# A change to a kernel

A Trainium2 kernel in raw Bass for eight cores. Each change is traced through the code before it is run; then its result is given, and at the end why.

## The inputs

From the reference program:

~~~python
kernel_name = 'mk_macaron_d1_jaxref_4096_70c49c'
~~~

The reference program's inputs, by name, type and shape, before any split over the cores:

~~~text
L0_attn_x: float32 [2, 4096, 4096]
L0_attn_Wq: float32 [4096, 4096]
L0_attn_Wk: float32 [128, 4096]
L0_attn_Wv: float32 [128, 4096]
L0_attn_Wo: float32 [4096, 4096]
L0_ffn_W_base: float32 [4096, 4096]
L0_ffn_b_base: float32 [4096]
L0_ffn_W_router: float32 [8, 4096]
L0_ffn_A: float32 [8, 16, 4096]
L0_ffn_B: float32 [8, 4096, 16]
~~~

## The kernel

This version passes the check below. Parts that the changes do not touch are left out, as marked.

~~~python
import numpy as np
import concourse.bass as bass
import concourse.mybir as mybir
from concourse.bass_utils import run_bass_kernel_spmd
from contextlib import ExitStack
F32 = mybir.dt.float32
BF16 = mybir.dt.bfloat16
AX = mybir.AxisListType
ALU = mybir.AluOpType
ACT = mybir.ActivationFunctionType
D = 4096
NC = 32
# ... lines 13 to 17 left out
SCALE = 1.0 / float(np.sqrt(128.0))
EPS = 1e-5
AW = 56784
def resh(ap, shape):
    names = [chr(97 + i) for i in range(len(shape))]
    return ap.rearrange("p (" + " ".join(names) + ") -> p " + " ".join(names),
                        **{n: s for n, s in zip(names, shape)})
class Region:
    def __init__(self, t, off, words):
        self.t, self.off, self.end = t, off, off + words
    def f32(self, words, shape=None):
        o = self.off
        self.off += words
        assert self.off <= self.end, (self.off, self.end)
        ap = self.t[:, o:o + words]
        return resh(ap, shape) if shape else ap
    def bf16(self, n, shape=None):
        ap = self.f32((n + 1) // 2).bitcast(BF16)
        return resh(ap, shape) if shape else ap
    def sub(self, words):
        o = self.off
        self.off += words
        assert self.off <= self.end, (self.off, self.end)
        return Region(self.t, o, words)
    def again(self):
        return Region(self.t, self.off, self.end - self.off)
# ... lines 44 to 50 stand in the diff
    wo_h = dt("wo", [NC, 128, D])
    wk_h = dt("wk", [128, D])
    wv_h = dt("wv", [128, D])
    wa_h = dt("wa", [128, D])
    wr_h = dt("wr", [128, NC * 8])
# ... lines 56 to 68 left out
    PS = E(nc.psum_tensor("PS", [128, 4096], F32))
    bank = lambda b: PS[:, b * 512:(b + 1) * 512]
    bankh = lambda b: PS[:, b * 512:(b + 1) * 512].bitcast(BF16)
    tk = lambda t: slice(t * 512, (t + 1) * 512)
    root = Region(arena, 0, AW)
    cst = root.sub(1488)
    XCR = [root.sub(8192) for _ in range(3)]
    OR = root.sub(16384)
    WR = [root.sub(2048) for _ in range(3)]
    SGR = root.sub(4096)
    KVR = root.sub(4096)
    xc = [r.again().bf16(NC * 512, (NC, 512)) for r in XCR]
    wring = [r.bf16(NC * 128, (NC, 128)) for r in WR]
    stg_r = SGR.again()
    stg = [stg_r.f32(2048) for _ in range(2)]
    idb = cst.bf16(128)
    onesb = cst.bf16(128)
    onesf = cst.f32(128)
    one1 = cst.f32(1)
    eps1 = cst.f32(1)
    eps4 = cst.f32(1)
    bh = cst.f32(NC)
# ... lines 91 to 93 left out
    eyef = cst.f32(128)
# ... lines 95 to 98 left out
    msk = cst.f32(32, (4, 8))
    m1 = cst.f32(4)
    m2 = cst.f32(4)
    dm = cst.f32(4)
    p1 = cst.f32(4)
# ... lines 104 to 130 stand in the diff
    OT = OR.again().bf16(2 * H * 512, (2, H, 512))
    x1r = XCR[1].again()
    f2 = dict(ar=x1r.bf16(NC * 136, (NC, 136)), bb=x1r.bf16(D),
              xs=[x1r.f32(512) for _ in range(4)], tmp=[x1r.f32(512) for _ in range(2)],
              hw=x1r.bf16(OWN))
    kv2 = KVR.again()
    f2.update(acc1=kv2.f32(1024), acc2=kv2.f32(1024), sqs=[kv2.f32(512) for _ in range(2)],
              rh=kv2.f32(1024))
    FF = {"f1": f1, "wo": f2, "f2": f2}
# ... lines 140 to 152 left out
    x2v = XCR[2].again().f32(8192)
    xbuf = [KVR.again().f32(4096), x2v[:, 0:4096], x2v[:, 4096:8192], SGR.again().f32(4096)]
    up0 = XCR[0].again().f32(8192)
    x2s = [up0[:, 4096 + k * 1024:4096 + (k + 1) * 1024] for k in range(4)]
    x2s += [x2v[:, k * 1024:(k + 1) * 1024] for k in range(8)]
# ... lines 158 to 170 stand in the diff
    C = {n: 0 for n in NAMES}
    def up(name, key, by=1):
        C[name] += by
        T[name, key] = C[name]
        return S[name], by
# ... lines 176 to 182 stand in the diff
    HALF = {key: m for m, key in enumerate(halves)}
    def half_src(key):
        k, hf = key
        cols = slice(hf * 2048, (hf + 1) * 2048)
        if k in ("wa", "wa2"):
# ... lines 188 to 201 left out
    def half_dst(key):
        k, hf = key
# ... lines 204 to 221 left out
    EV = [("f1",) + p for p in order1] + [("wo",) + p for p in ordero] + [("f2",) + p for p in order2]
# ... lines 223 to 232 left out
    for of in range(32):
        tile_last[of] = ("mk", ("f1", of, 2 if of < 29 else 1))
        tile_last[TO + of] = ("mout", ("wo", of, 1))
        tile_last[TF + of] = ("mk", ("f2", of, 1))
    tile_last[TK] = ("mkv", (1, 0))
# ... lines 238 to 248 stand in the diff
    for n in range(48):
        x1_after.append([])
        while nx < 48 and nx - (8 if nx < 36 else 4) <= n:
            x1_after[n].append(nx)
            nx += 1
# ... lines 254 to 286 left out
    def sync(sy):
        sy.dma_start(out=eyef, in_=eye_h).then_inc(*up("cst", 0, 16))
        sy.dma_start(out=bh, in_=bb_h).then_inc(*up("cst", 1, 16))
        sy.dma_start(out=vmf, in_=vm_h).then_inc(*up("cst", 2, 16))
        sy.dma_start(out=a01, in_=a01_h).then_inc(*up("cst", 3, 16))
        sy.dma_start(out=rst, in_=wr_h).then_inc(*up("cst", 4, 16))
        def half(*key):
            m = HALF[key]
# ... lines 295 to 313 stand in the diff
            stage, of, t = EV[n]
            k = n % 4
            if stage == "wo" and n - 96 < 4:
                sy.wait_ge(*at("mq", NU - 1))
            elif n >= 4:
                sy.wait_ge(*at("st%d" % k, n - 4))
                before, before_of, _ = EV[n - 4]
                if before != "f2":
                    sy.wait_ge(*at("sq", n - 4))
                    if before_of < 29:
                        sy.wait_ge(*at("acc", ("a1", n - 4)))
            if stage == "f2":
                m = EN["wo", of, t]
                sy.wait_ge(*at("st%d" % (m % 4), m))
            src = {"f1": xr_h, "wo": x1h, "f2": x2h}[stage]
            sy.dma_start(out=FF[stage]["xs"][k], in_=src[t, of]).then_inc(*up("xs%d" % k, n, 16))
        def x1_load(n):
            t, c = x1_seq[n]
            k = x1_slot[n]
            earlier = [j for j in range(n) if x1_slot[j] == k]
            if earlier:
                sy.wait_ge(*at(c1(earlier[-1]), earlier[-1]))
            for of in (c, c + 1):
                m = EN["f1", of, t]
# ... lines 338 to 377 stand in the diff
        for of in range(3, 29):
            if of + 3 < 32:
                tile(of + 3)
            for t in range(3):
                residual(n)
# ... lines 383 to 405 left out
        def table(t, j, earlier):
            sy.wait_ge(*at("mk", ("f1", 31, 1)))
            if earlier is not None:
                sy.wait_ge(*at("tables", (earlier, 1)))
            sy.dma_start(out=csr[2 * j], in_=cos_h[t]).then_inc(*up("cs%d" % j, (t, 0), 16))
            sy.dma_start(out=csr[2 * j + 1], in_=sin_h[t]).then_inc(*up("cs%d" % j, (t, 1), 16))
# ... lines 412 to 426 left out
        def x2_load(n):
            t, c = x2_seq[n]
            k = x2_slot[n]
            if n >= 20:
                sy.wait_ge(*at(c2(n - 8), n - 8))
# ... lines 432 to 452 left out
        for of in range(1, 29):
# ... lines 454 to 501 left out
        for of in range(3, 32):
            if of > 3 and of + 3 < 32:
                tile(TF + of + 3)
            for t in range(2):
                if (of, t) != (3, 0):
                    residual(n)
                    n += 1
            if of == 3:
                tile(TF + 6)
# ... lines 511 to 525 stand in the diff
            f = FF[stage]
            xs = f["xs"][n % 4]
            dst = {"f1": x1h, "wo": x2h, "f2": out_h}[stage]
            q.wait_ge(*at("evac", n))
            q.dma_start(out=dst[t, of], in_=xs).then_inc(*up("st%d" % (n % 4), n, 16))
            if sums:
                a1 = f["acc1"][:, tk(t)]
                a2 = f["acc2"][:, tk(t)]
                if (stage, t) in last_sum:
                    q.wait_ge(*at("acc", ("a2", last_sum[stage, t])))
                q.tensor_tensor(a1, a1, xs, ALU.add).then_inc(*up("acc", ("a1", n)))
# ... lines 537 to 554 stand in the diff
        def center1(first, count):
            for n in range(first, first + count):
                if n % 4 == 3:
                    t, c = x1_seq[n]
                    q.wait_ge(*at("rg%d" % x1_slot[n], n))
                    q.wait_ge(*at("meanback", ("f1", t)))
                    q.wait_ge(*at("mk", ("f1", 31, t)))
                    q.tensor_tensor(xc[t][:, c:c + 2, :], resh(ring4[x1_slot[n]], (2, 512)),
                                    f1["acc1"][:, tk(t)].unsqueeze(1).broadcast_to([128, 2, 512]),
                                    ALU.subtract).then_inc(*up("c1p", n))
# ... lines 565 to 580 left out
        for u in range(NU):
# ... lines 582 to 584 left out
            q.tensor_tensor(qrb[u % 2], rt1[u % 2], rt2[u % 2], ALU.add).then_inc(*up("qadd", u))
        q.wait_ge(*at("acczero", "wo"))
        q.drain()
        store("wo", 0, 0)
        store("wo", 0, 1)
        for of in range(1, 29):
            for t in range(2):
                store("wo", of, t)
        def center2(first, count):
            for n in range(first, first + count):
                if n % 4 == 3:
# ... lines 596 to 604 left out
                    q.tensor_tensor(xc3[t][:, c:c + 2, :], resh(x2s[x2_slot[n]], (2, 512)),
                                    f2["acc1"][:, tk(t)].unsqueeze(1).broadcast_to([128, 2, 512]),
                                    ALU.subtract).then_inc(*up("c2p", n))
# ... lines 608 to 617 left out
        for of, t in order2:
# ... lines 619 to 621 left out
    def scalar(a):
        def cast(*key, parts=1, behind=None):
            m = HALF[key]
            k, hf = key
            if behind is not None:
                a.wait_ge(*behind)
            a.wait_ge(*at("stg%d" % (m % 2), m))
            if not isinstance(k, str) and k >= 3 and hf == 0:
                a.wait_ge(*at(*tile_last[k - 3]))
            src, dst = resh(stg[m % 2], (16, 128)), half_dst(key)
            n = 16 // parts
            for j in range(parts - 1):
                a.activation(dst[:, j * n:(j + 1) * n, :], src[:, j * n:(j + 1) * n, :], ACT.Copy)
            a.activation(dst[:, 16 - n:16, :], src[:, 16 - n:16, :], ACT.Copy).then_inc(*up("cast", m))
# ... lines 636 to 663 stand in the diff
        def sq(stage, of, t):
            n = EN[stage, of, t]
            f = FF[stage]
            a.wait_ge(*at("evac", n))
            if stage == "wo" and n - 96 < 2:
                a.wait_ge(*at("acczero", "wo"))
            elif n >= 2:
                a.wait_ge(*at("acc", ("a2", n - 2)))
            a.activation(f["sqs"][n % 2], f["xs"][n % 4], ACT.Square).then_inc(*up("sq", n))
        def late(stage, of, t):
# ... lines 674 to 676 left out
            a.wait_ge(*at("evac", n))
            ps, po, pt = EV[n - 2]
            if po < 29:
                a.wait_ge(*at("acc", ("a2", n - 2)))
            else:
                a.wait_ge(*at("mstat", (ps, pt, po - 29)))
            a.activation(s[:, 0:512], f["xs"][n % 4], ACT.Copy)
            a.activation(s[:, 512:1024], f["xs"][n % 4], ACT.Square).then_inc(*up("sq", n))
        def stat(stage, t, mb):
            f = FF[stage]
# ... lines 687 to 727 stand in the diff
            for t in range(3):
                sq("f1", of, t)
        tile(31)
        late("f1", 29, 2)
# ... lines 732 to 744 left out
        def rs1(t):
            a2 = f1["acc2"][:, tk(t)]
            a.wait_ge(*at("varback", ("f1", t)))
            a.activation(a2, a2, ACT.Ln, bias=eps1, scale=1.0).then_inc(*up("ln", ("f1", t)))
            a.wait_ge(*at("ln", ("f1", t)))
            a.activation(a2, a2, ACT.Exp, scale=-0.5).then_inc(*up("rs1", t))
# ... lines 751 to 755 left out
        def ocopy(u):
# ... lines 757 to 763 left out
            a.activation(OT[:, u % 2, u // 2, :], bankh(7)[:, 0:512], ACT.Copy).then_inc(*up("ocopy", u))
        def sigmoid(u, k):
# ... lines 766 to 768 left out
            a.activation(sgb[u % 2][:, k * 512:(k + 1) * 512], bank(sc_bank(u, k)), ACT.Sigmoid,
                         scale=SCALE).then_inc(*up("sig", (u, k)))
# ... lines 771 to 783 left out
        for of in range(1, 29):
# ... lines 785 to 809 left out
        def rs2(t):
            rh = f2["rh"][:, tk(t)]
            a.wait_ge(*at("varback", ("wo", t)))
            a.activation(rh, f2["acc2"][:, tk(t)], ACT.Ln, bias=eps4, scale=4.0).then_inc(*up("ln", ("wo", t)))
            a.wait_ge(*at("ln", ("wo", t)))
            a.activation(rh, rh, ACT.Exp, scale=-0.5).then_inc(*up("rs1", ("wo", t)))
# ... lines 816 to 824 left out
        for of in range(3, 30):
            if of > 3:
                tile(TF + of + 2)
            if of == 3:
                tile(TF + 5)
    def vector(v):
        v.memset(onesb, 1.0 / D)
# ... lines 832 to 852 stand in the diff
            v.wait_ge(*at("mlow", (stage, t, 3)))
            v.tensor_copy(ltm, arv[:, :, 128:136])
            v.drain()
            v.reduce_max(m1, ltm, axis=AX.X)
            v.drain()
            v.tensor_tensor(eq1, ltm, b8(m1), ALU.is_equal)
            v.drain()
            v.scalar_tensor_tensor(msk, eq1, -1e30, ltm, ALU.mult, ALU.add)
            v.drain()
# ... lines 862 to 871 stand in the diff
            v.drain()
            v.tensor_tensor(eq1, eq1, eq2, ALU.add)
            v.drain()
            h4 = resh(hwt, (4, 8, 16))
            if (stage, t) != ("f1", 0):
                v.wait_ge(*at("mhwt", (stage, t - 1) if t > 0 else ("f1", 2)))
            for p in range(3):
                v.tensor_tensor(h4[:, p], resh(arv[:, p, 0:128], (8, 16)),
                                eq1[:, p, :].unsqueeze(2).broadcast_to([128, 8, 16]), ALU.mult)
            v.tensor_tensor(h4[:, 3], resh(arv[:, 3, 0:128], (8, 16)),
                            eq1[:, 3, :].unsqueeze(2).broadcast_to([128, 8, 16]),
                            ALU.mult).then_inc(*up("hwt", (stage, t)))
        def evac(stage, of, t):
            key = (stage, of, t)
            n = EN[key]
            f = FF[stage]
            xs = f["xs"][n % 4]
            b = bank(bank_of(key))
            v.wait_ge(*at("mout", key))
# ... lines 891 to 898 stand in the diff
                v.scalar_tensor_tensor(xs, b, bh[:, of:of + 1], xs, ALU.add, ALU.add).then_inc(*up("evac", n))
        def varback(stage, t, sb):
            a2 = FF[stage]["acc2"][:, tk(t)]
# ... lines 902 to 920 stand in the diff
        def center1(first, count):
            for n in range(first, first + count):
                if n % 4 != 3:
                    t, c = x1_seq[n]
                    v.wait_ge(*at("rg%d" % x1_slot[n], n))
                    if n % 16 == 0:
                        v.wait_ge(*at("meanback", ("f1", t)))
                        v.wait_ge(*at("mk", ("f1", 31, t)))
                    v.tensor_tensor(xc[t][:, c:c + 2, :], resh(ring4[x1_slot[n]], (2, 512)),
                                    bank(MB[t][0]).unsqueeze(1).broadcast_to([128, 2, 512]),
                                    ALU.subtract).then_inc(*up("c1v", n))
# ... lines 932 to 948 left out
        def tables(t, j):
            a2 = f1["acc2"][:, tk(t)]
            v.wait_ge(*at("cs%d" % j, (t, 1)))
            v.wait_ge(*at("rs1", t))
            v.tensor_tensor(tab[t][0], csr[2 * j], a2, ALU.mult)
            v.tensor_tensor(tab[t][1], csr[2 * j + 1], a2, ALU.mult).then_inc(*up("tables", (t, 1)))
            v.drain()
# ... lines 956 to 959 left out
        def keys(t):
# ... lines 961 to 964 left out
            rotate(bank(kv_bank[t][0]), tab[t], f1["tmp"][0], f1["tmp"][1]).then_inc(*up("kvhalf", (t, 0)))
            v.drain()
            v.tensor_tensor(krb[:, tk(t)], f1["tmp"][0], f1["tmp"][1], ALU.add).then_inc(*up("krope", t))
        def values(t):
            j = t % 2
            v.wait_ge(*at("mkv", (t, 1)))
            if t == 2:
                v.wait_ge(*at("mstat", ("f1", 1, 2)))
# ... lines 973 to 1008 left out
        def combine(u, p):
# ... lines 1010 to 1031 left out
            v.scalar_tensor_tensor(ob, U[:, 260:388], sm[:, 5:6], r2,
                                   ALU.mult, ALU.add).then_inc(*up("comb", (u, p)))
# ... lines 1034 to 1041 left out
        v.memset(f2["acc2"], 0.0).then_inc(*up("acczero", "wo"))
        for of, t in ordero[:58]:
            evac("wo", of, t)
        def center2(first, count):
            for n in range(first, first + count):
                if n % 4 != 3:
# ... lines 1048 to 1055 left out
                    v.tensor_tensor(xc3[t][:, c:c + 2, :], resh(x2s[x2_slot[n]], (2, 512)),
                                    bank(MB2[t][0]).unsqueeze(1).broadcast_to([128, 2, 512]),
                                    ALU.subtract).then_inc(*up("c2v", n))
# ... lines 1059 to 1074 left out
        for of in range(3):
            evac("f2", of, 0)
        gating("f2", 1)
        for of, t in order2[3:]:
            evac("f2", of, t)
    def tensor(t_):
        pe = t_
        def weights(k, c):
            if c == 0:
# ... lines 1084 to 1105 stand in the diff
                    pe.wait_ge(*at("hwcopy", ("f1", t - 1)))
                if t > 0 and p == 2:
                    pe.wait_ge(*at("hwt", ("f1", t - 1)))
            else:
                if t == 0 and p == 0:
                    pe.wait_ge(*at("cast", HALF[("bs2", 1)]))
                    pe.wait_ge(*at("varback", ("wo", 0)))
                if t == 0 and p == 2:
                    pe.wait_ge(*at("varback", ("wo", 1)))
                if t == 1 and p == 0:
                    pe.wait_ge(*at("hwcopy", ("f2", 0)))
# ... lines 1117 to 1147 stand in the diff
                pe.transpose(bankh(4)[:, p * 128:(p + 1) * 128], hwt[:, p * 128:(p + 1) * 128], idb)
            pe.transpose(bankh(4)[:, 384:512], hwt[:, 384:512], idb).then_inc(*up("mhwt", (stage, t)))
        def products(key, xct, k, between=None, stop=False, last=True):
            w = wring[k % 3]
            b = bank(bank_of(key))
            prior = before_in_bank(key)
            if prior is not None:
                pe.wait_ge(*at("evac", EN[prior]))
            for c in range(NC):
                weights(k, c)
                mm = pe.matmul(b, w[:, c, :], xct[:, c, :], start=(c == 0), stop=(stop and c == NC - 1))
                if c == NC - 1:
                    mm.then_inc(*up("mout" if stop else "mk", key))
                if between is not None:
                    between(c)
        def bias(key):
            stage, of, t = key
            f = FF[stage]
            if of < 3:
                pe.wait_ge(*at("hwcopy", (stage, t)))
            pe.matmul(bank(bank_of(key)), f["bb"][:, of * 128:(of + 1) * 128], f["hw"][:, tk(t)], start=False,
                      stop=True).then_inc(*up("mout", key))
        def stat(stage, t, n, mb, sb):
            f = FF[stage]
            if n == 0:
                last = EN[stage, 28, t]
                pe.wait_ge(*at("acc", ("a2", last)))
                pe.matmul(bank(mb), onesf, f["acc1"][:, tk(t)], start=True, stop=False)
                pe.matmul(bank(sb), onesf, f["acc2"][:, tk(t)], start=True, stop=False)
            m = EN[stage, 29 + n, t]
            s = f["sqs"][m % 2].bitcast(BF16)
            pe.wait_ge(*at("sq", m))
# ... lines 1180 to 1209 stand in the diff
                bias(("f1", of, t))
        def stat1(t, n):
# ... lines 1212 to 1219 stand in the diff
            return between
        def stat11(c):
            if c == 18:
                pe.wait_ge(*at("c1v", 14))
                pe.wait_ge(*at("varback", ("f1", 2)))
                stat("f1", 1, 0, *MB[1])
        def group1(of, t, between=None):
# ... lines 1227 to 1237 left out
        def keyval(t, which, between=None):
# ... lines 1239 to 1241 left out
            if (t, which) == (2, 0):
                pe.wait_ge(*at("evac", EN["f1", 30, 0]))
            if (t, which) == (2, 1):
                pe.wait_ge(*at("evac", EN["f1", 29, 1]))
            if (t, which) == (0, 0):
                pe.wait_ge(*at("evac", EN["f1", 30, 1]))
            if (t, which) == (0, 1):
                pe.wait_ge(*at("evac", EN["f1", 31, 1]))
# ... lines 1250 to 1283 left out
        def queries(u, between=None):
            h, hf = u // 2, u % 2
# ... lines 1286 to 1362 left out
        def last_head(t):
            pe.wait_ge(*at("ocopy", NU - 2 + t))
            pe.matmul(bank(t), wring[TO % 3][:, 31, :], OT[:, t, 31, :], start=False,
                      stop=True).then_inc(*up("mout", ("wo", 0, t)))
# ... lines 1367 to 1378 left out
        for of in range(1, 29):
# ... lines 1380 to 1399 left out
            return run
        def group2(of, t, between=None):
            products(("f2", of, t), xc3[t], TF + of, between)
        group2(0, 0, centred(0, stat2(1, 2)))
# ... lines 1404 to 1410 stand in the diff
        for of in range(3):
# ... lines 1412 to 1418 stand in the diff
        group2(3, 0)
        bias(("f2", 3, 0))
        for of in range(3):
            bias(("f2", of, 1))
        for of in range(3, 32):
# ... lines 1424 to 1453 left out
def kernel(L0_attn_x, L0_attn_Wq, L0_attn_Wk, L0_attn_Wv, L0_attn_Wo,
           L0_ffn_W_base, L0_ffn_b_base, L0_ffn_W_router, L0_ffn_A, L0_ffn_B):
    x = np.asarray(L0_attn_x, np.float32)
    B, S, _ = x.shape
    f = lambda a: np.asarray(a, np.float32)
    wr = f(L0_ffn_W_router)
    shared = dict(
        wb=_tiles(f(L0_ffn_W_base)),
        wq=_tiles(f(L0_attn_Wq)),
        wo=_tiles(f(L0_attn_Wo)),
        wk=_tiles(f(L0_attn_Wk))[0],
        wv=_tiles(f(L0_attn_Wv))[0],
        wa=_tiles(f(L0_ffn_A).reshape(128, D))[0],
        wr=np.ascontiguousarray(wr.reshape(8, NC, 128).transpose(2, 1, 0)).reshape(128, NC * 8),
        bs=np.ascontiguousarray(np.transpose(f(L0_ffn_B), (0, 2, 1)).reshape(128, D)),
# ... lines 1469 to 1474 left out
    for c in range(8):
# ... lines 1476 to 1482 left out
        xs = xe[perm]
# ... lines 1484 to 1492 left out
        for qch in range(8):
            a1[:, qch] = lin[np.arange(128) + (qch % 2) * 128]
        a0 = (np.float32(1.0) - a1).astype(np.float32)
        if qc == 0:
            a0[:, 0:2] = 0.0
# ... lines 1498 to 1504 stand in the diff
            a01=np.ascontiguousarray(np.stack([a0, a1], axis=2).reshape(128, 16)),
            vm=np.ascontiguousarray(np.broadcast_to(valid, (128, NKC))))
        in_maps.append(m)
    res = run_bass_kernel_spmd(nc, in_maps, core_ids=list(range(8)))
# ... lines 1509 to 1516 left out
~~~

## The check

Each version is built for the chip and then run in the instruction-level simulator with its race detector on. The run must end, and the outputs must be finite and agree with the reference within bounds. A version can fail by a data race, a semaphore race, a deadlock, NaN or inf, wrong values, a read of memory that it has not written, or a refusal by the build. The simulator fills memory that was never written with NaN and refuses most reads of bytes that still belong to an earlier tile.

## Change 1, to the kernel above

~~~diff
--- before.py
+++ after.py
@@ -44,7 +44,7 @@
 def program(T):
     nc = bass.Bass("TRN2", target_bir_lowering=False, dynamic_dma_scratch_size=2048)
     dt = lambda n, s, d=F32, k="ExternalInput": nc.dram_tensor(n, s, d, kind=k).ap()
-    xp_h = dt("xp", [12, 128, NC * 128])
+    xp_h = dt("xp", [12, 128, D])
     xr_h = dt("xr", [3, NC, 128, 512])
     wb_h = dt("wb", [NC, 128, D])
     wq_h = dt("wq", [NC, 128, D])
@@ -104,27 +104,28 @@
     p2 = cst.f32(4)
     rcol = cst.f32(4)
     hwt = cst.bf16(512)
-    msb = [cst.f32(128) for _ in range(2)]
+    stats = [cst.f32(48, (8, 6)) for _ in range(2)]
+    meanvar = [cst.f32(2) for _ in range(2)]
+    std = [cst.f32(1) for _ in range(2)]
+    rstd = [cst.f32(1) for _ in range(2)]
     o1 = OR.again()
     ring_r = o1.sub(4736)
     ring4 = [ring_r.again().f32(4096)[:, k * 1024:(k + 1) * 1024] for k in range(4)]
     ring4 += [KVR.again().f32(4096)[:, k * 1024:(k + 1) * 1024] for k in range(4)]
     f_ar = ring_r.bf16(NC * 136, (NC, 136))
-    f_sq = ring_r.bf16(NC * 128, (NC, 128))
-    f_hs = ring_r.f32(512)
+    xnt = [ring_r.bf16(D)]
     f1 = dict(ar=f_ar, acc1=o1.f32(1536), acc2=o1.f32(1536))
     bbr = o1.sub(2048)
     f1["bb"] = bbr.again().bf16(D)
     csr = [bbr.f32(512) for _ in range(4)]
     hwr = o1.sub(768)
     f1["hw"] = hwr.bf16(EXT)
-    rhr = o1.sub(1536)
-    f1["rh"] = rhr.again().f32(1536)
-    tabh = [rhr.f32(512) for _ in range(2)]
+    tpr = o1.sub(2048)
+    xnt.append(tpr.again().bf16(D))
+    tabh = [tpr.f32(512) for _ in range(2)]
+    f1["tmp"] = [tpr.f32(512) for _ in range(2)]
     xsr = o1.sub(2048)
     f1["xs"] = [xsr.f32(512) for _ in range(4)]
-    tmr = o1.sub(1024)
-    f1["tmp"] = [tmr.f32(512) for _ in range(2)]
     sqr = o1.sub(1024)
     f1["sqs"] = [sqr.again().f32(1024)[:, k * 512:(k + 1) * 512] for k in range(2)]
     vTb = [sqr.bf16(512) for _ in range(2)]
@@ -158,13 +159,13 @@
     upo = OR.again().f32(8192)
     x2s += [upo[:, k * 1024:(k + 1) * 1024] for k in range(8)]
     xc3 = [xc[0], xc[2]]
-    NAMES = ["cst", "setup", "idb", "router", "cast", "mean", "square", "sqrt", "pcopy", "hwcopy", "acczero",
-             "center", "rstd", "dmul", "gate", "hwt", "evac", "hsum", "acc",
-             "mmean", "mlow", "mvar", "mrcol", "mhwt", "mk", "mout", "mstat",
+    NAMES = ["cst", "setup", "cast", "rcopy", "pcopy", "hwcopy", "acczero",
+             "moments", "sqrt", "normed", "turned", "mturn", "dmul", "hwt", "evac", "acc",
+             "mlow", "mrcol", "mhwt", "mk", "mout", "mstat",
              "sq", "meanback", "varback", "ln", "rs1", "tables", "kvhalf", "krope", "vmul", "vdone",
              "mkv", "mvt", "c1v", "c1p", "mq", "rope", "qadd", "msc", "sig", "mav", "comb", "mtr", "ocopy",
              "c2v", "c2p"]
-    NAMES += ["stg%d" % k for k in range(2)] + ["xp%d" % k for k in range(4)]
+    NAMES += ["stg%d" % k for k in range(2)] + ["xa%d" % k for k in range(4)] + ["xb%d" % k for k in range(4)]
     NAMES += ["xs%d" % k for k in range(4)] + ["st%d" % k for k in range(4)]
     NAMES += ["rg%d" % k for k in range(8)] + ["ry%d" % k for k in range(20)] + ["cs%d" % k for k in range(2)]
     S = {n: E(nc.semaphore("s_" + n)) for n in NAMES}
@@ -176,7 +177,7 @@
     def at(name, key):
         return S[name], T.get((name, key), 1)
     TK, TV, TQ, TO, TF = 32, 33, 34, 66, 98
-    halves = [("wa", 0), ("wa", 1)] + [(k, hf) for k in range(3) for hf in range(2)] + [("bs", 0), ("bs", 1)]
+    halves = [(0, 0), (0, 1), (1, 0), (1, 1), ("wa", 0), ("wa", 1), (2, 0), (2, 1), ("bs", 0), ("bs", 1)]
     halves += [(k, hf) for k in range(3, TO + 7) for hf in range(2)] + [("wa2", 0), ("wa2", 1)]
     halves += [(TO + 7, 0), (TO + 7, 1), ("bs2", 0), ("bs2", 1)]
     halves += [(k, hf) for k in range(TO + 8, TF + 32) for hf in range(2)]
@@ -238,11 +239,7 @@
     tile_last[TV] = ("mkv", (1, 1))
     for h in range(H):
         tile_last[TQ + h] = ("mq", 2 * h + 1)
-    xslot = [i % 3 if i < 8 else (0, 3)[i % 2] for i in range(12)]
-    xp_after = {0: 3, 1: 4, 2: 5, 3: 6, 4: 7, 5: 9, 6: 8, 8: 10, 9: 11}
-    b6_seq = [("mean", i) for i in range(5)] + [("rc", 0)] + [("mean", i) for i in range(5, 9)]
-    b6_seq += [("rc", 1)] + [("mean", i) for i in range(9, 12)] + [("rc", 2), ("rc", 3), ("rc", 4)]
-    b6_before = dict(zip(b6_seq[1:], b6_seq))
+    xslot = [0, 1, 2, 0, 1, 2, 0, 1, 2, 0, 3, 0]
     x1_seq = [(t, c) for t in (2, 0, 1) for c in range(0, NC, 2)]
     x1_slot = [n % 8 if n < 32 else n % 4 for n in range(48)]
     x1_after, nx = [], 8
@@ -295,19 +292,20 @@
             if m >= 2:
                 sy.wait_ge(*at("cast", m - 2))
             if m in (10, 11):
-                sy.wait_ge(*at("center", 11))
+                sy.wait_ge(*at("normed", 10))
             sy.dma_start(out=stg[m % 2], in_=half_src(key)).then_inc(*up("stg%d" % (m % 2), m, 16))
         def tile(k):
             half(k, 0)
             half(k, 1)
         def piece(i):
             k = xslot[i]
-            if i == 9:
+            if i == 10:
                 sy.wait_ge(*at("cast", HALF[("bs", 1)]))
             earlier = [j for j in range(i) if xslot[j] == k]
             if earlier:
-                sy.wait_ge(*at("center", earlier[-1]))
-            sy.dma_start(out=xbuf[k], in_=xp_h[i]).then_inc(*up("xp%d" % k, i, 16))
+                sy.wait_ge(*at("normed", earlier[-1]))
+            sy.dma_start(out=xbuf[k][:, 0:2048], in_=xp_h[i][:, 0:2048]).then_inc(*up("xa%d" % k, i, 16))
+            sy.dma_start(out=xbuf[k][:, 2048:4096], in_=xp_h[i][:, 2048:4096]).then_inc(*up("xb%d" % k, i, 16))
         def residual(n):
             if n >= len(EV):
                 return
@@ -338,40 +336,36 @@
                 sy.wait_ge(*at("st%d" % (m % 4), m))
             if n < 8:
                 sy.wait_ge(*at("hwcopy", ("f1", 2)))
-                sy.wait_ge(*at("mvar", 11))
-                sy.wait_ge(*at("mmean", 11))
-                sy.wait_ge(*at("center", 10))
+                sy.wait_ge(*at("mturn", (10, 3)))
+                sy.wait_ge(*at("normed", 11))
             sy.dma_start(out=resh(ring4[k], (2, 512)), in_=x1h[t, c:c + 2].rearrange("c p n -> p c n")
                          ).then_inc(*up("rg%d" % k, n, 16))
         def x1_loads_behind(first, count):
             for n in range(first, first + count):
                 for m in x1_after[n]:
                     x1_load(m)
-        piece(0)
+        for i in range(4):
+            piece(i)
+        tile(0)
+        tile(1)
         half("wa", 0)
         half("wa", 1)
-        piece(1)
-        piece(2)
-        tile(0)
-        piece(3)
-        tile(1)
-        piece(4)
         tile(2)
-        piece(5)
+        for i in range(4, 8):
+            piece(i)
         half("bs", 0)
         half("bs", 1)
-        piece(6)
         for n in range(4):
             residual(n)
-        for i in (4, 5, 6):
-            piece(xp_after[i])
-        for n in range(4, 7):
-            residual(n)
-        for i in (8, 9):
-            piece(xp_after[i])
-        for n in range(7, 13):
+        for i in range(8, 12):
+            piece(i)
+            if i > 8:
+                residual(i - 5)
+        for n in range(7, 10):
             residual(n)
         tile(3)
+        for n in range(10, 13):
+            residual(n)
         tile(4)
         tile(5)
         n = 13
@@ -511,15 +505,6 @@
     def gpsimd(q):
         q.wait_ge(*at("acczero", "f1"))
         q.drain()
-        def hsum(i):
-            x = xbuf[xslot[i]]
-            q.wait_ge(*at("xp%d" % xslot[i], i))
-            if i > 0:
-                q.wait_ge(*at("mmean", i - 1))
-            q.tensor_tensor(f_hs, x[:, 0:512], x[:, 512:1024], ALU.add).then_inc(*up("hsum", (i, 1)))
-            for k in range(2, 8):
-                q.wait_ge(*at("hsum", (i, k - 1)))
-                q.tensor_tensor(f_hs, f_hs, x[:, k * 512:(k + 1) * 512], ALU.add).then_inc(*up("hsum", (i, k)))
         last_sum = {}
         def store(stage, of, t, sums=True):
             n = EN[stage, of, t]
@@ -537,18 +522,9 @@
                 q.wait_ge(*at("sq", n))
                 q.tensor_tensor(a2, a2, f["sqs"][n % 2], ALU.add).then_inc(*up("acc", ("a2", n)))
                 last_sum[stage, t] = n
-        for i in range(5):
-            hsum(i)
-        for i in (5, 6, 7):
-            hsum(i)
-        for of in range(3):
-            store("f1", of, 0)
-        for i in (8, 9, 10, 11):
-            hsum(i)
-        for of in range(3):
-            store("f1", of, 1)
-        for of in range(3):
-            store("f1", of, 2)
+        for t in range(3):
+            for of in range(3):
+                store("f1", of, t)
         for of in range(3, 29):
             for t in range(3):
                 store("f1", of, t)
@@ -636,28 +612,24 @@
         def tile(k, parts=1):
             cast(k, 0, parts=parts)
             cast(k, 1, parts=parts)
-        def mean(i):
-            a.wait_ge(*at("mmean", i))
-            if i >= 2:
-                a.wait_ge(*at("center", i - 2))
-            a.activation(msb[i % 2], bank(6)[:, 0:128], ACT.Copy).then_inc(*up("mean", ("mean", i)))
-        def square(i):
+        def deviation(i):
+            a.wait_ge(*at("moments", i))
+            a.activation(std[i % 2], meanvar[i % 2][:, 1:2], ACT.Sqrt, bias=eps4, scale=4.0).then_inc(*up("sqrt", i))
+        def turned(i):
             t, p = i // 4, i % 4
-            a.wait_ge(*at("center", i))
-            if i > 0:
-                a.wait_ge(*at("mvar", i - 1))
-            a.activation(f_sq, xc[t][:, :, p * 128:(p + 1) * 128], ACT.Square).then_inc(*up("square", i))
+            for g in range(4):
+                a.wait_ge(*at("mturn", (i, g)))
+                a.activation(xc[t][:, 8 * g:8 * g + 8, p * 128:(p + 1) * 128],
+                             resh(bankh(6 + g % 2)[:, 0:1024], (8, 128)), ACT.Copy).then_inc(*up("turned", (i, g)))
         def gate(stage, t):
-            key = ("rc", t if stage == "f1" else 3 + t)
-            a.wait_ge(*at("mrcol", (stage, t)))
-            if key != ("rc", 0):
-                a.wait_ge(*at("hwt", b6_last_gate(stage, t)))
-            a.activation(rcol, bank(6)[:, 0:4], ACT.Copy).then_inc(*up("mean", key))
+            if stage == "f2":
+                a.wait_ge(*at("mrcol", t))
+                if t > 0:
+                    a.wait_ge(*at("hwt", (stage, t - 1)))
+                a.activation(rcol, bank(6)[:, 0:4], ACT.Copy).then_inc(*up("rcopy", t))
             a.wait_ge(*at("dmul", (stage, t)))
             a.activation(p1, dm, ACT.Sigmoid, scale=2.0)
             a.activation(p2, dm, ACT.Sigmoid, scale=-2.0).then_inc(*up("pcopy", (stage, t)))
-        def b6_last_gate(stage, t):
-            return (stage, t - 1) if t > 0 else ("f1", 2)
         def hwcopy(stage, t):
             a.wait_ge(*at("mhwt", (stage, t)))
             a.activation(FF[stage]["hw"][:, tk(t)], bankh(4)[:, 0:512], ACT.Copy).then_inc(*up("hwcopy", (stage, t)))
@@ -687,41 +659,41 @@
             a.wait_ge(*at("mstat", (stage, t, 2)))
             a.activation(f["acc1"][:, tk(t)], bank(mb), ACT.Copy)
             a.activation(f["acc2"][:, tk(t)], bank(mb), ACT.Square).then_inc(*up("meanback", (stage, t)))
+        for i in range(3):
+            deviation(i)
+            turned(i)
+        cast(0, 0)
+        deviation(3)
+        turned(3)
+        cast(0, 1)
+        tile(1)
         a.wait_ge(*at("cst", 4))
         a.activation(f1["ar"][:, :, 128:136], resh(rst, (NC, 8)), ACT.Copy)
         cast("wa", 0)
         cast("wa", 1)
-        tile(0)
-        mean(0)
-        for i in range(4):
-            mean(i + 1)
-            square(i)
-            if i == 0:
-                tile(1)
-            if i == 1:
-                tile(2)
-            if i == 2:
-                cast("bs", 0)
-                cast("bs", 1)
-        for t in range(3):
-            a.wait_ge(*at("mvar", 4 * t + 3))
-            if t == 0:
-                a.wait_ge(*at("setup", 0))
-            a.activation(f1["rh"][:, tk(t)], bank(7), ACT.Sqrt, bias=eps4, scale=4.0).then_inc(*up("sqrt", t))
-            gate("f1", t)
-            hwcopy("f1", t)
-            if t < 2:
-                for i in range(4 * t + 4, 4 * t + 7):
-                    mean(i + 1)
-                    square(i)
-            for of in range(3):
-                sq("f1", of, t)
-            if t < 2:
-                i = 4 * t + 7
-                if t == 0:
-                    mean(i + 1)
-                square(i)
+        tile(2)
+        gate("f1", 0)
+        hwcopy("f1", 0)
+        for i in range(4, 8):
+            deviation(i)
+            turned(i)
+        cast("bs", 0)
+        cast("bs", 1)
+        for of in range(3):
+            sq("f1", of, 0)
+        deviation(8)
+        gate("f1", 1)
+        hwcopy("f1", 1)
+        for of in range(3):
+            deviation(9 + of)
+            turned(8 + of)
+            sq("f1", of, 1)
+        turned(11)
         tile(3)
+        gate("f1", 2)
+        hwcopy("f1", 2)
+        for of in range(3):
+            sq("f1", of, 2)
         tile(4)
         for of in range(3, 29):
             tile(of + 2)
@@ -832,21 +804,32 @@
         v.memset(onesf, 1.0 / D)
         v.memset(one1, 1.0)
         v.memset(eps1, EPS)
-        v.memset(eps4, 4.0 * EPS).then_inc(*up("setup", 0))
+        v.memset(eps4, 4.0 * EPS)
         v.wait_ge(*at("cst", 4))
-        v.tensor_copy(idb, eyef)
+        v.tensor_copy(idb, eyef).then_inc(*up("setup", 1))
         v.tensor_copy(vmb, vmf)
         v.drain()
         v.tensor_scalar(bh, bh, 0.5, None, ALU.mult)
         v.memset(f1["acc1"], 0.0)
         v.memset(f1["acc2"], 0.0).then_inc(*up("acczero", "f1"))
-        def center(i):
-            t, p = i // 4, i % 4
-            v.wait_ge(*at("mean", ("mean", i)))
-            v.wait_ge(*at("xp%d" % xslot[i], i))
-            v.tensor_tensor(xc[t][:, :, p * 128:(p + 1) * 128], resh(xbuf[xslot[i]], (NC, 128)),
-                            msb[i % 2].unsqueeze(1).broadcast_to([128, NC, 128]),
-                            ALU.subtract).then_inc(*up("center", i))
+        def normalise(i):
+            j, k = i % 2, xslot[i]
+            x = xbuf[k]
+            for g in range(8):
+                if g == 0:
+                    v.wait_ge(*at("xa%d" % k, i))
+                if g == 4:
+                    v.wait_ge(*at("xb%d" % k, i))
+                v.bn_stats(stats[j][:, g, :], x[:, g * 512:(g + 1) * 512])
+            v.drain()
+            v.bn_aggr(meanvar[j], stats[j]).then_inc(*up("moments", i))
+            v.wait_ge(*at("sqrt", i))
+            v.reciprocal(rstd[j], std[j])
+            v.drain()
+            if i >= 2:
+                v.wait_ge(*at("mturn", (i - 2, 3)))
+            v.tensor_scalar(xnt[j], x, meanvar[j][:, 0:1], rstd[j], ALU.subtract,
+                            ALU.mult).then_inc(*up("normed", i))
         arv = resh(PS[:, 4 * 512:6 * 512], (4, 256))
         b8 = lambda x: x.unsqueeze(2).broadcast_to([128, 4, 8])
         def gating(stage, t):
@@ -862,10 +845,13 @@
             v.reduce_max(m2, msk, axis=AX.X)
             v.drain()
             v.tensor_tensor(eq2, msk, b8(m2), ALU.is_equal)
-            v.tensor_tensor(dm, m1, m2, ALU.subtract)
-            v.drain()
-            v.wait_ge(*at("mean", ("rc", t if stage == "f1" else 3 + t)))
-            v.tensor_tensor(dm, dm, rcol, ALU.mult).then_inc(*up("dmul", (stage, t)))
+            if stage == "f1":
+                v.tensor_tensor(dm, m1, m2, ALU.subtract).then_inc(*up("dmul", (stage, t)))
+            else:
+                v.tensor_tensor(dm, m1, m2, ALU.subtract)
+                v.drain()
+                v.wait_ge(*at("rcopy", t))
+                v.tensor_tensor(dm, dm, rcol, ALU.mult).then_inc(*up("dmul", (stage, t)))
             v.wait_ge(*at("pcopy", (stage, t)))
             v.scalar_tensor_tensor(eq1, eq1, 2.0, b8(p1), ALU.mult, ALU.mult)
             v.scalar_tensor_tensor(eq2, eq2, 2.0, b8(p2), ALU.mult, ALU.mult)
@@ -891,8 +877,10 @@
             v.wait_ge(*at("xs%d" % (n % 4), n))
             if stage == "wo":
                 v.tensor_tensor(xs, b, xs, ALU.add).then_inc(*up("evac", n))
+            elif stage == "f1":
+                v.scalar_tensor_tensor(xs, b, bh[:, of:of + 1], xs, ALU.add, ALU.add).then_inc(*up("evac", n))
             else:
-                if stage == "f2" and of == 0:
+                if of == 0:
                     v.wait_ge(*at("rs1", ("wo", t)))
                 v.tensor_tensor(b, b, f["rh"][:, tk(t)], ALU.mult)
                 v.drain()
@@ -902,19 +890,20 @@
             v.wait_ge(*at("meanback", (stage, t)))
             v.tensor_tensor(a2, bank(sb), a2, ALU.subtract).then_inc(*up("varback", (stage, t)))
         for i in range(4):
-            center(i)
-        for t in range(3):
-            rh = f1["rh"][:, tk(t)]
-            v.wait_ge(*at("sqrt", t))
-            v.reciprocal(rh, rh).then_inc(*up("rstd", t))
-            gating("f1", t)
-            if t < 2:
-                for i in range(4 * t + 4, 4 * t + 7):
-                    center(i)
-            for of in range(3):
-                evac("f1", of, t)
-            if t < 2:
-                center(4 * t + 7)
+            normalise(i)
+        gating("f1", 0)
+        for i in range(4, 8):
+            normalise(i)
+        for of in range(3):
+            evac("f1", of, 0)
+        normalise(8)
+        gating("f1", 1)
+        for of in range(3):
+            normalise(9 + of)
+            evac("f1", of, 1)
+        gating("f1", 2)
+        for of in range(3):
+            evac("f1", of, 2)
         for of in range(3, 29):
             for t in range(3):
                 evac("f1", of, t)
@@ -1084,22 +1073,28 @@
                 pe.wait_ge(*at("cast", HALF[(k, 0)]))
             if c == 16:
                 pe.wait_ge(*at("cast", HALF[(k, 1)]))
-        def mean(i):
-            pe.wait_ge(*at("hsum", (i, 7)))
+        def turn(i):
+            x = xnt[i % 2]
             if i == 0:
-                pe.wait_ge(*at("setup", 0))
-            else:
-                pe.wait_ge(*at("mean", b6_before[("mean", i)]))
-            for k in range(3):
-                pe.matmul(bank(6)[:, 0:128], onesf, f_hs[:, k * 128:(k + 1) * 128], start=(k == 0), stop=False)
-            pe.matmul(bank(6)[:, 0:128], onesf, f_hs[:, 384:512], start=False, stop=True).then_inc(*up("mmean", i))
+                pe.wait_ge(*at("setup", 1))
+            pe.wait_ge(*at("normed", i))
+            for g in range(4):
+                b = bankh(6 + g % 2)
+                if g >= 2:
+                    pe.wait_ge(*at("turned", (i, g - 2)))
+                elif i > 0:
+                    pe.wait_ge(*at("turned", (i - 1, g + 2)))
+                for c in range(7):
+                    pe.transpose(b[:, c * 128:(c + 1) * 128], x[:, (8 * g + c) * 128:(8 * g + c + 1) * 128], idb)
+                pe.transpose(b[:, 896:1024], x[:, (8 * g + 7) * 128:(8 * g + 8) * 128],
+                             idb).then_inc(*up("mturn", (i, g)))
         def lowrank(stage, xct, t, p):
             b, o = 4 + p // 2, (p % 2) * 256
             dst = bank(b)[:, o:o + 136]
             ar = FF[stage]["ar"]
             cols = slice(p * 128, (p + 1) * 128)
             if stage == "f1":
-                pe.wait_ge(*at("center", 4 * t + p))
+                pe.wait_ge(*at("turned", (4 * t + p, 3)))
                 if t == 0 and p == 0:
                     pe.wait_ge(*at("cast", HALF[("wa", 1)]))
                 if t > 0 and p == 0:
@@ -1117,31 +1112,15 @@
             for c in range(NC - 1):
                 pe.matmul(dst, xct[:, c, cols], ar[:, c, :], start=(c == 0), stop=False)
             pe.matmul(dst, xct[:, 31, cols], ar[:, 31, :], start=False, stop=True).then_inc(*up("mlow", (stage, t, p)))
-        def variance(i):
-            t, p = i // 4, i % 4
-            dst = bank(7)[:, p * 128:(p + 1) * 128]
-            pe.wait_ge(*at("square", i))
-            if p == 0 and t > 0:
-                pe.wait_ge(*at("sqrt", t - 1))
-            for c in range(NC - 1):
-                pe.matmul(dst, onesb, f_sq[:, c, :], start=(c == 0), stop=False)
-            pe.matmul(dst, onesb, f_sq[:, 31, :], start=False, stop=True).then_inc(*up("mvar", i))
-        def work(i):
-            lowrank("f1", xc[i // 4], i // 4, i % 4)
-            variance(i)
-        def rcolumn(stage, t):
-            rh = FF[stage]["rh"][:, tk(t)]
-            if stage == "f1":
-                pe.wait_ge(*at("rstd", t))
-                pe.wait_ge(*at("mean", b6_before[("rc", t)]))
-            else:
-                pe.wait_ge(*at("rs1", ("wo", t)))
-                if t == 1:
-                    pe.wait_ge(*at("mean", ("rc", 3)))
+        def rcolumn(t):
+            rh = f2["rh"][:, tk(t)]
+            pe.wait_ge(*at("rs1", ("wo", t)))
+            if t == 1:
+                pe.wait_ge(*at("rcopy", 0))
             for p in range(3):
                 pe.matmul(bank(6)[:, p:p + 1], rh[0:1, p * 128:(p + 1) * 128], one1[0:1, 0:1], start=True, stop=True)
             pe.matmul(bank(6)[:, 3:4], rh[0:1, 384:512], one1[0:1, 0:1], start=True,
-                      stop=True).then_inc(*up("mrcol", (stage, t)))
+                      stop=True).then_inc(*up("mrcol", t))
         def gtrans(stage, t):
             pe.wait_ge(*at("hwt", (stage, t)))
             for p in range(3):
@@ -1180,30 +1159,39 @@
             pe.matmul(bank(mb), onesb, s[:, 0:512], start=False, stop=(n == 2))
             pe.matmul(bank(sb), onesb, s[:, 512:1024], start=False,
                       stop=(n == 2)).then_inc(*up("mstat", (stage, t, n)))
-        mean(0)
+        def lowranks(t):
+            for p in range(4):
+                lowrank("f1", xc[t], t, p)
         for i in range(4):
-            mean(i + 1)
-            work(i)
-        for t in range(3):
-            rcolumn("f1", t)
-            gtrans("f1", t)
-            for of in range(3):
-                if of == 0:
-                    pe.wait_ge(*at("center", 4 * t + 3))
-                    if t == 0:
-                        pe.wait_ge(*at("cast", HALF[("bs", 1)]))
-                products(("f1", of, t), xc[t], of)
-                if t < 2:
-                    i = 4 * t + 4 + of
-                    mean(i + 1)
-                    work(i)
-            for of in range(3):
-                bias(("f1", of, t))
-            if t < 2:
-                i = 4 * t + 7
-                if t == 0:
-                    mean(i + 1)
-                work(i)
+            turn(i)
+        pe.wait_ge(*at("turned", (3, 3)))
+        products(("f1", 0, 0), xc[0], 0)
+        products(("f1", 1, 0), xc[0], 1)
+        lowranks(0)
+        products(("f1", 2, 0), xc[0], 2)
+        gtrans("f1", 0)
+        for i in range(4, 8):
+            turn(i)
+        lowranks(1)
+        pe.wait_ge(*at("cast", HALF[("bs", 1)]))
+        for of in range(3):
+            bias(("f1", of, 0))
+        products(("f1", 0, 1), xc[1], 0)
+        gtrans("f1", 1)
+        bias(("f1", 0, 1))
+        turn(8)
+        for of in (1, 2):
+            products(("f1", of, 1), xc[1], of)
+            bias(("f1", of, 1))
+            turn(8 + of)
+        turn(11)
+        lowranks(2)
+        products(("f1", 0, 2), xc[2], 0)
+        gtrans("f1", 2)
+        bias(("f1", 0, 2))
+        for of in (1, 2):
+            products(("f1", of, 2), xc[2], of)
+            bias(("f1", of, 2))
         for of in range(3, 29):
             for t in range(3):
                 products(("f1", of, t), xc[t], of)
@@ -1212,8 +1200,7 @@
             def between(c):
                 if c == 18:
                     if n == 0 and t == 2:
-                        pe.wait_ge(*at("mean", ("rc", 2)))
-                        pe.wait_ge(*at("sqrt", 2))
+                        pe.wait_ge(*at("turned", (11, 3)))
                         pe.wait_ge(*at("hwcopy", ("f1", 2)))
                         pe.wait_ge(*at("hwt", ("f1", 2)))
                     stat("f1", t, n, *MB[t])
@@ -1404,7 +1391,7 @@
         for p in range(4):
             lowrank("f2", xc3[0], 0, p)
         group2(1, 0)
-        rcolumn("f2", 0)
+        rcolumn(0)
         group2(2, 0)
         gtrans("f2", 0)
         group2(0, 1, centred(1))
@@ -1412,7 +1399,7 @@
             bias(("f2", of, 0))
         for p in range(4):
             lowrank("f2", xc3[1], 1, p)
-        rcolumn("f2", 1)
+        rcolumn(1)
         group2(1, 1)
         group2(2, 1)
         gtrans("f2", 1)
@@ -1498,7 +1485,7 @@
             a1[:, 0:2] = 1.0
         m = dict(shared)
         m.update(
-            xp=np.ascontiguousarray(xs.reshape(12, 128, NC, 128).transpose(0, 3, 2, 1)).reshape(12, 128, NC * 128),
+            xp=np.ascontiguousarray(xs.reshape(12, 128, D)),
             xr=np.ascontiguousarray(xs.reshape(3, 512, NC, 128).transpose(0, 2, 3, 1)),
             cosx=np.ascontiguousarray(cos.T.reshape(128, 3, 512).transpose(1, 0, 2)),
             sinx=np.ascontiguousarray(s2.reshape(128, 3, 512).transpose(1, 0, 2)),
~~~

### Trace

1. Hunks in order.
   - `xp_h` keeps its size, with 4096 columns.
   - `cst` loses `msb`; gains `stats`, `meanvar`, `std`, `rstd`.
   - `ring_r` holds `f_ar` and `xnt[0]`; `tpr` holds `xnt[1]`, aliased by `tabh` and `tmp`; `rh` leaves `f1`.
   - `NAMES`, `halves` and `xslot` change.
   - Sync: `piece` becomes two DMAs on `xa`/`xb`; guards use `normed` and `mturn`; the prologue is reordered.
   - GpSimd loses `hsum`.
   - Scalar: `deviation`, `turned`, a new `gate`, a new prologue.
   - Vector: `normalise`, a branch in `gating`, a branch in `evac`, a new prologue.
   - Tensor: `turn` on banks 6 and 7, a `turned` wait in `lowrank`, `rcolumn` for f2 only, a new prologue and `stat1` wait.
   - Host: `xp` becomes token rows.

2. Space. `cst` loses 256 words and gains 96+4+2+2 = 104. `ring_r`: 2176 + 2048 = 4224 of 4736. `tpr`: 2048 for `xnt[1]`, or four times 512. In `o1`, 1536 + 1024 becomes 2048. Everything shrinks, so space closes.

3. Values. `xs.reshape(12, 128, D)` puts a token on each partition. `Sqrt` with `scale=4.0` and `bias=eps4` gives 2·sqrt(var+eps); the reciprocal gives half the usual factor, the same as the old `rh`. The f1 `evac` now adds `b`, `bh` (halved) and `xs` with no `rh`: the factor sits in the operand instead, for the products and for the lowrank part that passes through `hw` alike. `dm` drops `rcol` because the logits already carry the half factor; `scale=2.0` stays. Transposed block 8g+c lands in `xc[t][:, 8g+c, p*128:...]`, token on the column. The values agree.

4. Operands. `bn_stats` takes 512 columns and writes 6; `bn_aggr` takes (8,6) and writes 2. `tensor_scalar` has two fp32 [128,1] scalars, one dtype, as the Trainium skill's Vector page asks. The transposes are bf16 to bf16, eight times 128, filling 2 KiB exactly; pairs are aligned words, which the skill's PSUM page says land at their own address. Legal.

5. Is `eps4` ready for `deviation(0)`, now that the `setup` wait is gone? It waits `moments` 0, raised by Vector after the memset and several drains. Ready. `idb`: `tensor_copy(idb, eyef).then_inc(*up("setup", 1))`, after all five `cst` loads; `turn(0)` waits it. Closed.

6. `normalise(i)` on one engine: `bn_stats`, drain, `bn_aggr`; then `sqrt` i is awaited, which follows `moments` i, so `meanvar` is complete. `reciprocal`, drain, then `tensor_scalar`. `std[j]` is rewritten by `deviation(i+2)`, after `moments` i+2, later in Vector's stream than the read. `xnt[j]` is rewritten after `mturn` (i-2,3). Both DMA halves are awaited, at g 0 and g 4, each on its own semaphore. Nothing open.

7. Banks 6 and 7. Turn i, g 0 writes bank 6 after `turned` (i-1,2); g 1 writes bank 7 after (i-1,3); g 2 after (i,0); g 3 after (i,1). Scalar reads only after `mturn` (i,g). First trip i=0 has no earlier user; middle i=5 and last i=11 fit the same chain. `stat1` waits `turned` (11,3). No collision.

8. Aliases. `xbuf[1]` and `xbuf[2]` lie in `xc[2]`. The first writer of `xc[2]` is `turned(8)`, behind `mturn` (8,0), behind `normed` 8; pieces 7 (slot 1) and 8 (slot 2) are the last there, both read by then. Piece 10 in `SGR` waits the cast of ("bs",1), index 9; halves 10 and 11 wait `normed` 10. `ring4[0..3]` overlies `f_ar` and `xnt[0]`: `x1_load` waits `hwcopy` ("f1",2) and `mturn` (10,3), the last reader of slot 0. `ring4[4..7]` is `KVR`: `normed` 11, the last piece in slot 0. `tmp` and `tabh` are written in the later attention phase. All covered.

9. Does gating lose a needed drain on `eq2`? In f1, `eq2` is written, then `dm`, with no drain, then `pcopy` is awaited before `eq2` is read. `pcopy` follows `dmul`, raised when `dm` completes after `eq2` on Vector's strict FIFO, so the round trip orders it. `dm` is rewritten only after `pcopy` of the previous t. For f2, `rcol` t=1 waits `hwt` ("f2",0), and `rcolumn(1)` waits `rcopy` 0.

10. Deadlock, start. Sync issues pieces 0 to 2; piece 3 waits `normed` 0, which needs only piece 0, `deviation(0)` and the `cst` loads issued ahead of the pieces. Scalar: deviation, turned for 0 to 2; `normalise(2)` needs `mturn` (0,3), available. `cast(0, 0)` comes after piece 3 on sync, fine. Halves 0 to 7 wait cast m-2, in the cast order of Scalar: tile 0, tile 1, wa, tile 2. PE then runs products 0 and 1, `lowranks(0)`, and gating 0 proceeds.

11. Middle. `normalise(4..7)` needs pieces 4 to 7, waiting `normed` 1 to 4. `lowranks(1)` waits `hwcopy` ("f1",0), which Scalar does before `deviation(4)`. Biases of t=0 wait the bs cast, done before `sq`. Evacs use residuals 0 to 2. Residual 4 waits `st`, `sq` and `acc` of n=0. Piece 11 waits `normed` 9; residual 6 follows. `evac` n=3,4,5 use residuals issued by then.

12. Last part. `normalise(10)` needs `deviation(10)`, after `turned(8)` and `sq` n=3, after `evac` n=3, which Vector did earlier. `normalise(11)` needs `mturn` (9,3); PE does turn 9 after the bias of (1,1), and Scalar's `turned(9)` precedes `deviation(11)`. Residual 9 waits `sq` 5, before Scalar's `tile(3)`. `tile(3)` waits `mk` ("f1",0,2), which PE issues before `gtrans("f1", 2)`, so `gate("f1", 2)` behind the cast is not in a cycle. Residuals 10 to 12 wait `sq` 6 to 8, before `tile(4)`.

13. Banks 4 and 5. `lowranks(t)` waits `hwcopy` t-1 for bank 4 and `hwt` t-1 for bank 5. `gtrans` waits `hwt`, the end of Vector's reads. `bank_of` is left out; the old prologue kept three open products beside 4 to 7, so the new order asks nothing more of it.

14. The definition of `rst` is left out, and its read moves later; nothing printed overwrites it. No fault was found. The riskiest new access is `turned(8)` writing `xc[2]` over pieces 7 and 8, closed by `pe.wait_ge(*at("normed", i))`. A pass is the forecast.

Verdict before the run: it passes the check (chance of passing: 82 in 100).

### Result

The version passed the check. It also gave the right result on a Trainium2 chip.

## Why change 1 passed

A near version deadlocked:

~~~text
DeadlockException: Deadlock detected!
simulate(): machine quiescent with 5 timeline(s) still parked — deadlock:
  Core 0: DVE waits for ACT, ACT waits for DVE.
  Core 0: DVE is stuck at I-6028 (EventSemaphore, just before kernel.py:819): s_sqrt (Sem108) is 8 and must be >= 9. ACT I-3272 (Activation, kernel.py:616) would add 1, but comes 6 instructions after I-3266, where ACT is stuck; 3 more instructions would add to it.
  Core 0: ACT is stuck at I-3266 (EventSemaphore, just before kernel.py:628): s_dmul (Sem112) is 1 and must be >= 2. DVE I-6045 (TensorTensor, kernel.py:841) would add 1, but comes 17 instructions after I-6028, where DVE is stuck; 3 more instructions would add to it.
[cut]
~~~

From that version to this one:

~~~diff
--- before.py
+++ after.py
@@ -362,7 +362,9 @@
             if i > 8:
                 residual(i - 5)
-        for n in range(7, 13):
+        for n in range(7, 10):
             residual(n)
         tile(3)
+        for n in range(10, 13):
+            residual(n)
         tile(4)
         tile(5)
@@ -611,8 +613,9 @@
             cast(k, 0, parts=parts)
             cast(k, 1, parts=parts)
+        def deviation(i):
+            a.wait_ge(*at("moments", i))
+            a.activation(std[i % 2], meanvar[i % 2][:, 1:2], ACT.Sqrt, bias=eps4, scale=4.0).then_inc(*up("sqrt", i))
         def turned(i):
             t, p = i // 4, i % 4
-            a.wait_ge(*at("moments", i))
-            a.activation(std[i % 2], meanvar[i % 2][:, 1:2], ACT.Sqrt, bias=eps4, scale=4.0).then_inc(*up("sqrt", i))
             for g in range(4):
                 a.wait_ge(*at("mturn", (i, g)))
@@ -658,6 +661,8 @@
             a.activation(f["acc2"][:, tk(t)], bank(mb), ACT.Square).then_inc(*up("meanback", (stage, t)))
         for i in range(3):
+            deviation(i)
             turned(i)
         cast(0, 0)
+        deviation(3)
         turned(3)
         cast(0, 1)
@@ -671,4 +676,5 @@
         hwcopy("f1", 0)
         for i in range(4, 8):
+            deviation(i)
             turned(i)
         cast("bs", 0)
@@ -676,7 +682,9 @@
         for of in range(3):
             sq("f1", of, 0)
+        deviation(8)
         gate("f1", 1)
         hwcopy("f1", 1)
         for of in range(3):
+            deviation(9 + of)
             turned(8 + of)
             sq("f1", of, 1)
~~~

The place most likely to break is the cross-wait between Scalar and Vector around tile 8. Vector runs `normalise(8)` before `gating("f1", 1)`, and `normalise` blocks on `v.wait_ge(*at("sqrt", i))`. Scalar runs `gate("f1", 1)`, which blocks on `dmul`, and Vector raises that only inside the gating.

The line that keeps this right is `deviation(8)`, placed on Scalar ahead of `gate("f1", 1)`. It needs only `moments` 8, which `bn_aggr` raises before Vector's wait, so `sqrt` reaches 9 and Vector goes on to raise `dmul`. The rule comes from the code: each engine issues its stream in order, so a count must be issued ahead of any wait that depends on it.

In the near version the square root sat inside `turned(i)`, and `turned(8)` followed `gate("f1", 1)`. The message fits: DVE parked with `s_sqrt` at 8 needing 9, ACT parked with `s_dmul` at 1 needing 2, each increment behind the other's stuck instruction.

`deviation(9 + of)` serves the same order for tiles 9 to 11: Vector issues `evac("f1", of, 1)` behind `normalise(9 + of)`, and Scalar's `sq("f1", of, 1)` waits for that `evac`, so the square root must be issued ahead of that `sq`. The moved residuals break a further cycle, which the message does not name: `residual(10)` waits for `sq` 6, which Scalar issues behind `tile(3)`, and in the near version sync issued the halves of tile 3 behind `residual(10)`.

The trace in hindsight. The forecast was right. The deadlock was sought in steps 10 to 12, but the deciding pair was never tested: `deviation(8)` ahead of `gate("f1", 1)` against `normalise(8)` ahead of `gating("f1", 1)`. Step 12 covers tiles 10 and 11 and the place of `tile(3)`; step 11 stops at tiles 4 to 7.

Step 10 overstates one detail: `half` waits for a cast only under `if m >= 2`, so halves 0 and 1 wait for none; nothing turned on it. 

Step 13 rested on the left-out `bank_of`; the run meets no bank conflict there.

To carry over. When a helper both feeds another engine and waits on it, as a square root inside a copy-back routine did here, compare the two engines' streams at each later call and check that every count is issued before a wait that depends on it.
